# A change to a kernel

A Trainium2 kernel in raw Bass. Each change is traced through the code before it is run; then its result is given, and at the end why.

## The inputs

The reference program's inputs, by name, type and shape:

~~~text
L0_attn_x: float32 [8, 512, 128]
L0_attn_Wq: float32 [128, 1024]
L0_attn_bq: float32 [1024]
L0_attn_Wk: float32 [128, 64]
L0_attn_bk: float32 [64]
L0_attn_Wv: float32 [128, 64]
L0_attn_bv: float32 [64]
L0_attn_Wo: float32 [1024, 128]
L0_attn_bo: float32 [128]
L0_ffn_gate_w: float32 [128, 8]
L0_ffn_gate_b: float32 [8]
L0_ffn_w1: float32 [8, 128, 128]
L0_ffn_b1: float32 [8, 128]
L0_ffn_w2: float32 [8, 128, 128]
L0_ffn_b2: float32 [8, 128]
L0_ffn_w3: float32 [8, 128, 128]
L0_ffn_b3: float32 [8, 128]
~~~

## The kernel

This version passes the check below. Parts that the changes do not touch are left out, as marked.

~~~python
from contextlib import ExitStack
import concourse.bass as bass
from concourse import mybir
F32 = mybir.dt.float32
F32R = mybir.dt.float32r
ALU = mybir.AluOpType
ACT = mybir.ActivationFunctionType
AX = mybir.AxisListType
P = 128
EPS = 1e-5
def wait(engine, semaphore, value):
    if isinstance(value, int) and value <= 0:
        return
    engine.wait_ge(semaphore, value)
def at(start, count=1):
    return slice(start, start + count) if isinstance(start, int) else bass.ds(start, count)
def macaron_kernel(nc, x, Wq, bq, Wk, bk, Wv, bv, Wo, bo, gate_w, gate_b, w1, b1, w2, b2, w3, b3, out):
    B, S, D = x.shape
    E = gate_w.shape[1]
    DK = Wk.shape[1]
    H = Wq.shape[1] // DK
    TPB = S // P
    NT = B * TPB
    NCH = H * DK // P
    SLOT = 32
    GROUPS = B // TPB
    QUADS = H // TPB
    HPQ = H // QUADS
# ... lines 29 to 31 left out
    with ExitStack() as ctx:
        def sb(name, shape, dt=F32):
            return ctx.enter_context(nc.sbuf_tensor(name, shape, dt))
        def bank(name):
            return ctx.enter_context(nc.psum_tensor(name, [P, 512], F32))
        def sem(name):
            return ctx.enter_context(nc.semaphore(name))
# ... lines 39 to 41 left out
        whi = sb("whi", [P, 3, E, P], F32R)
        wlo = sb("wlo", [P, 3, E, P], F32R)
        wqhi = sb("wqhi", [P, H * DK], F32R)
        wqlo = sb("wqlo", [P, H * DK], F32R)
        gws = sb("gws", [P, SLOT])
        wks = sb("wks", [P, 2 * DK])
        wvs = sb("wvs", [P, DK])
        wos = sb("wos", [P, NCH, D])
        R_B1, R_B2, R_B3, R_BQ, R_BO, R_BK, ROWS = 0, E, 2 * E, 3 * E, 3 * E + NCH, 3 * E + NCH + 1, 3 * E + NCH + 2
        bcol = sb("bcol", [P, ROWS])
# ... lines 52 to 55 left out
        stats = sb("stats", [P, NT, 6])
# ... lines 57 to 62 left out
        xn = sb("xn", [P, 2, TPB, D])
# ... lines 64 to 66 left out
        gst = sb("gst", [P, GROUPS, 4])
        tm = sb("tm", [P, NT])
        indp = sb("indp", [P, NT, SLOT])
        picksT = sb("picksT", [P, 2, B, P])
        indT, wT = (picksT[:, u] for u in range(2))
        t1 = xn[:, :, :, :].rearrange("p u j d -> p u (j d)")
        t2 = sb("t2", [P, 2, S])
        wraw = [picksT[:, 0, :, :].rearrange("p b t -> p (b t)"), picksT[:, 1, :, :].rearrange("p b t -> p (b t)"),
                t2[:, :, :].rearrange("p u s -> p (u s)"), wos[:, :, :].rearrange("p c n -> p (c n)")]
        vacc = sb("vacc", [P, E, B])
        wsum = sb("wsum", [P, E])
        vv = sb("vv", [P, 2, E])
        vrep = sb("vrep", [P, TPB, SLOT])
        VB = xn[:, 1, :, :]
        wd = nc.dram_tensor("wd", [E, B, TPB, P], F32, kind="Internal").ap()
        prs = wb1[:, 0:GROUPS, :]
        lgs = wb1[:, 2, :]
        wp = wb1[:, 3:5, :].rearrange("p u s -> p (u s)").rearrange("p (t e) -> p t e", e=SLOT)
        def small(k):
            return wb1[:, 5 + k // 2, 256 * (k % 2):256 * (k % 2 + 1)].rearrange("p (t e) -> p t e", e=E)
        pt, ta, tb, oh1, oh2, wtok = (small(k) for k in range(6))
        brow = wb1[0:ROWS, 4, 0:P]
        QA = sb("QA", [P, QUADS, HPQ, S], F32R)
        QB = sb("QB", [P, QUADS, HPQ, S], F32R)
        XA = sb("XA", [P, 2, S], F32R)
# ... lines 92 to 101 left out
        OT = sb("OT_xnT", [P, NCH, S])
# ... lines 103 to 105 left out
        xaT = t1[:, 1, :]
        yT = t2[:, 1, :]
        rzb = indp[:, :, :].rearrange("p t e -> p (t e)").rearrange("p (u s) -> p u s", s=S)
        Vn = t2[:, 0, 0:TPB * DK].rearrange("p (j d) -> p j d", j=TPB)
        zc = t2[0:HPQ * 16, 0, TPB * DK:TPB * DK + S // 16]
        rc = t2[0:HPQ * 16, 0, TPB * DK + S // 16:TPB * DK + 2 * S // 16]
        OZ = wb1
        xh = QB[:, 0:2, :, :].rearrange("p u h s -> p (u h) s")
        xl = QB[:, 2:4, :, :].rearrange("p u h s -> p (u h) s")
        def xnT(f, b):
            return PT[:, b % PD, :] if f else OT[:, b, :]
        h1h, h1l, h2h, h2l = (QA[:, k, 0:2, :] for k in range(4))
        psS = [bank("psS0"), bank("psS1")]
        psP = [bank("psP0"), bank("psP1")]
        psO = [bank("psO0"), bank("psO1")]
        X0, X1 = psX = [bank("psX0"), bank("psX1")]
        update_banks = psS + psP + psO
# ... lines 123 to 128 stand in the diff
        s_rows = sem("bias_rows_loaded")
        s_gb = sem("gate_bias_loaded")
        s_zero = sem("zeroed")
        s_id0 = sem("ident_zeroed")
        s_id = sem("ident_ready")
        s_bt = sem("bias_transposed")
        s_bc = sem("bias_columns")
        s_nb3 = sem("negated_b3")
        s_stats = sem("token_stats")
        s_ln = sem("ln_chain")
        s_var = sem("variance_ready")
        s_std = sem("std_ready")
        def ffn_sems(f):
# ... lines 142 to 147 left out
            return {n: sem(f"f{f}_{n}") for n in names}
        F = [ffn_sems(0), ffn_sems(1)]
        s_axn = sem("a_xn_done")
        s_x0f, s_x0d = sem("x0_filled"), sem("x0_drained")
        s_x1f, s_x1d = sem("x1_filled"), sem("x1_drained")
        s_khi = sem("k_high")
        s_ksw, s_vhi, s_vsw = sem("keys_switched"), sem("values_high"), sem("values_switched")
        s_qhi = sem("q_high")
        s_qdup = sem("q_high_copied")
        s_s, s_max = sem("scores_for_max"), sem("max_done")
        s_mrow = sem("max_row_placed")
        s_st, s_exp, s_pv = sem("scoresT_done"), sem("exp_done"), sem("pv_done")
        s_xal = sem("xa_low")
        s_lop, s_lod = sem("exp_low_by_pool"), sem("exp_low_by_dve")
        s_oz = sem("head_taken")
        s_zc, s_rc, s_rzd, s_rzb = sem("sums_spread"), sem("reciprocals"), sem("reciprocals_written"), sem("reciprocals_back")
        s_sc = sem("quad_scaled")
        s_out = sem("out_written")
        s_pads = sem("pads_zeroed")
        s_u, s_uc = sem("update_added"), sem("update_copied")
        block = ctx.enter_context(nc.Block())
        X0_START, X0_PER_B = 6, 10
        X1_PER_B = 7
        def x0_use(b, idx):
            return X0_START + X0_PER_B * b + idx
        def x1_use(b, idx):
            return X1_PER_B * b + idx
        def x0_of_q(b, i, ch):
            if i >= 2:
                return x0_use(b, 2 * (i - 2) + ch)
# ... lines 178 to 183 stand in the diff
            return 3 if isinstance(b, int) and b == 0 else x0_use(b - 1, 5)
        def x1_of_xt(b):
            return 0 if isinstance(b, int) and b == 0 else x1_use(b - 1, 3)
        def x1_of_mt(b, i):
            first, last = (isinstance(b, int) and b == e for e in (0, B - 1))
# ... lines 189 to 197 left out
        def side_steps(i, n, has_prev, has_next):
# ... lines 199 to 226 left out
            if has_prev and i == 1:
                todo += {0: [("out", 0)], 1: [("out", 1)], 2: [("out", 2)], 3: [("out", 3)],
                         4: [("y_bias", None)], 6: [("y_back", None)], 7: [("add_y", None)]}.get(n, [])
# ... lines 230 to 234 left out
        def gate_steps(f):
            part = [("stats", b) for b in range(TPB)]
            if f == 0:
# ... lines 238 to 251 stand in the diff
            with engine.Fori(1, B - 1) as b:
                body(b, True, True)
            body(B - 1, True, False)
        @block.sync
        def _(sp):
# ... lines 257 to 263 left out
            for c in range(2):
                sp.dma_start(brow[R_BK:R_BK + 1, DK * c:DK * (c + 1)], bk.rearrange("(c p) -> c p", p=DK)).then_inc(s_rows, 16)
# ... lines 266 to 271 left out
            for k, a in enumerate((w1, w2, w3)):
                sp.dma_start(wraw[k].rearrange("p (e o) -> p e o", e=E), a.rearrange("e d o -> d e o")).then_inc(s_wf, 16)
            sp.dma_start(wraw[3], Wq).then_inc(s_wf, 16)
            for c in range(2):
                sp.dma_start(wks[:, DK * c:DK * (c + 1)], Wk).then_inc(s_wa, 16)
            sp.dma_start(wvs[:, :], Wv).then_inc(s_wa, 16)
# ... lines 278 to 332 left out
            for b in range(B):
                sp.wait_ge(F[1]["x_updated"], b + 1)
# ... lines 335 to 337 left out
        def _(pool):
# ... lines 339 to 342 left out
            def q_copy(b, i, ch):
                wait(pool, s_qhi, 2 * (QUADS * b + i) + ch + 1)
                q = QA[0:DK, i, 2 * ch:2 * ch + 2, :].bitcast(F32)
                one = ones[0:DK, 0:1].unsqueeze(2).to_broadcast([DK, 2, S])
                pool.tensor_tensor(QB[0:DK, i, 2 * ch:2 * ch + 2, :], q, one, ALU.mult).then_inc(s_qdup, 1)
            def exp_low(b, i, n):
                N = STEPS * (QUADS * b + i) + n
                pool.wait_ge(s_exp, N + 1)
                pool.tensor_tensor(Pl[:, n % PD, :], PT[:, n % PD, :], Ph[:, n % PD, :].bitcast(F32), ALU.subtract
                                   ).then_inc(s_lop, 1)
            def xa_low(b):
# ... lines 354 to 360 stand in the diff
            def gate(f):
                s = F[f]
                for stage, arg in gate_steps(f):
                    if stage == "turn":
# ... lines 365 to 367 left out
                        pool.wait_ge(s["xnT_ready"], arg + 1)
                        pool.tensor_tensor(xl[:, arg, :], xnT(f, arg), xh[:, arg, :].bitcast(F32), ALU.subtract
                                           ).then_inc(s["x_low"], 1)
# ... lines 371 to 375 left out
            def experts(f):
                s = F[f]
                def split2(e, m):
                    pool.wait_ge(s["h2_high"], m + 1)
                    pool.tensor_tensor(h2l[:, e % 2, :], t2[:, e % 2, :], h2h[:, e % 2, :].bitcast(F32), ALU.subtract
                                       ).then_inc(s["h2_ready"], 1)
# ... lines 382 to 386 left out
            def add_update(b):
                pool.wait_ge(s_uc, b)
# ... lines 389 to 398 stand in the diff
                        q_copy(0, i, ch)
                def body(b, has_prev, has_next):
# ... lines 401 to 410 left out
            pool.wait_ge(s_bt, 1)
# ... lines 412 to 418 left out
        @block.tensor
        def _(pe):
# ... lines 421 to 426 stand in the diff
                    pe.wait_ge(s["xn_done"], TPB * (b + 1))
                    wait(pe, s["xnT_ready"], b - 1)
                    for j in range(TPB):
                        mm = pe.transpose(psS[b % 2][:, P * j:P * (j + 1)], xn[:, b % 2, j, :], ident[:, :])
                    mm.then_inc(s["xn_transposed"], 1)
                def logits(b):
                    if f == 0 and b == 0:
                        pe.wait_ge(s_gb, 16 * (1 + TPB))
                    pe.wait_ge(s["xnT_ready"], b + 1)
                    q = b % TPB
                    pe.matmul(psO[b // TPB][SLOT * q:SLOT * (q + 1), :], gws[:, :], xnT(f, b), start=True, stop=True
                              ).then_inc(s["logits_done"], 1)
                pending = None
                for stage, arg in gate_steps(f):
                    if stage == "turn":
                        if f == 1 and arg == 0:
                            pe.wait_ge(s_oz, H * B)
                        turn_x(arg)
# ... lines 445 to 451 stand in the diff
                        pe.wait_ge(s["probs_ready"], arg + 1)
                        if f == 1 and arg == 1:
                            pe.wait_ge(s_x1d, X1_ALL)
# ... lines 455 to 460 stand in the diff
                    elif stage == "out":
                        for k in arg:
# ... lines 463 to 471 stand in the diff
                        q = b % TPB
                        mm = pe.transpose(banks[b // TPB][:, P * q:P * (q + 1)],
                                          src[:, TPB * b:TPB * (b + 1), :].rearrange("p t e -> p (t e)"), ident[:, :])
                        if q == TPB - 1:
                            mm.then_inc(s["picks_transposed"], 1)
                pe.matmul(psX[0][:, 0:NT * E], ones[:, :], wtok[:, :, :].rearrange("p t e -> p (t e)"), start=True, stop=True
# ... lines 478 to 518 stand in the diff
                body(B - 1, False)
            def update(f):
                s = F[f]
                pe.wait_ge(s["v_ready"], 1)
# ... lines 523 to 537 stand in the diff
                for j in range(TPB):
                    mm = pe.transpose(X1[:, P * j:P * (j + 1)], xn[:, 0, j, :], ident[:, :])
                mm.then_inc(s_x1f, 1)
            def k_proj(b):
                wait(pe, s_x1d, x1_of_xt(b) + 1)
# ... lines 543 to 561 stand in the diff
                    wait(pe, s_x0d, x0_of_q(b, i, 2 * k // STEPS) + 1)
                if k == 0:
# ... lines 564 to 567 left out
                pe.matmul(psS[k % 2][:, :], QA[:, i, h, P * j:P * (j + 1)], (KAn if i == 0 else KA)[:, :], start=True, stop=True
# ... lines 569 to 602 left out
            def out_proj(b, k):
# ... lines 604 to 607 left out
                for c in (2 * k, 2 * k + 1):
                    mm = pe.matmul(X1[:, :], wos[:, c, :], OT[:, c, :], start=(c == 0), stop=(c == NCH - 1))
                if c == NCH - 1:
                    mm.then_inc(s_x1f, 1)
            def y_back(b):
                wait(pe, s_x1d, x1_of_yt(b))
                for j in range(TPB):
                    mm = pe.transpose(X1[:, P * j:P * (j + 1)], yT[:, P * j:P * (j + 1)], ident[:, :])
# ... lines 616 to 636 stand in the diff
                            late = before(b, i, n, LAG) if n >= LAG or i or has_prev else None
                            if late and n == 0:
# ... lines 639 to 666 left out
            gate(1)
            experts(1)
# ... lines 669 to 674 stand in the diff
                dst = wqhi[:, :] if k == 3 else whi[:, k, :, :].rearrange("p e o -> p (e o)")
                act.copy(dst, wraw[k]).then_inc(s_wh, 1)
            def root(k):
                act.wait_ge(s_var, k + 1)
                act.activation(std[:, PARTS[k]], var[:, PARTS[k]], ACT.Sqrt).then_inc(s_std, 1)
            def gate(f):
                s = F[f]
                for stage, arg in gate_steps(f):
                    if stage == "turn":
                        act.wait_ge(s["xn_transposed"], arg + 1)
                        if f == 1:
                            wait(act, s["x_low"], arg - PD + 1)
                            wait(act, s["logits_done"], arg - PD + 1)
# ... lines 688 to 696 stand in the diff
                                       ).then_inc(s["gate_exp"], 1)
                    elif stage == "end_head":
                        take_head(B - 1, QUADS - 1, HPQ - 1)
# ... lines 700 to 707 stand in the diff
                for g in range(GROUPS):
                    act.wait_ge(s["picks_transposed"], GROUPS + g + 1)
# ... lines 710 to 743 stand in the diff
                body(B - 1, False)
            def x_turned(b):
                wait(act, s_x1f, x1_of_xt(b) + 1)
                if not (isinstance(b, int) and b == 0):
                    act.wait_ge(s_x0f, x0_of_q(b - 1, QUADS - 1, 1) + 1)
                act.copy(XA[:, 0, :], X1[:, :])
                act.copy(xaT, X1[:, :]).then_inc(s_x1d, 1)
            def k_high(b):
                wait(act, s_x0f, x0_of_k(b) + 1)
                wait(act, s_ksw, b)
                if not (isinstance(b, int) and b == 0):
                    act.wait_ge(s_s, STEPS * (QUADS * (b - 1) + 1))
                act.activation(KAn[:, :], X0[:, :], ACT.Identity, bias=bcol[:, R_BK:R_BK + 1]).then_inc(s_khi, 1)
            def q_high(b, i, ch):
# ... lines 758 to 765 stand in the diff
                N = STEPS * (QUADS * b + i) + n
                act.wait_ge(s_st, N + 1)
                wait(act, s_pv, N - PD + 1)
                act.activation(PT[:, n % PD, :], psP[n % 2][:, :], ACT.Exp, scale=SCALE)
                act.activation(Ph[:, n % PD, :], psP[n % 2][:, :], ACT.Exp, scale=SCALE).then_inc(s_exp, 1)
            def take_head(b, i, h):
                act.wait_ge(s_pv, TPB * (H * b + HPQ * i + h + 1))
                wait(act, s_sc, QUADS * b + i - 1)
                act.copy(OZ[:, HPQ * (i % 2) + h, :], psO[h % 2][:, :]).then_inc(s_oz, 1)
            def y_bias(b):
                wait(act, s_x1f, x1_of_op(b) + 1)
                act.activation(yT, X1[:, :], ACT.Identity, bias=bcol[:, R_BO:R_BO + 1]).then_inc(s_x1d, 1)
            def copy_update(b):
# ... lines 779 to 791 stand in the diff
                            root(3)
                        q_high(0, i, ch)
# ... lines 794 to 817 left out
        def _(dve):
# ... lines 819 to 828 left out
            dve.tensor_copy(KB[DK:P, :], lgs[DK:P, :]).then_inc(s_zero, 1)
            dve.wait_ge(s_zero, 2)
            dve.tensor_copy(KB[DK:DK + 1, :], prs[0:1, 0, :]).then_inc(s_zero, 1)
            ln_count = [0]
            def ln_link(ins):
                ln_count[0] += 1
                ins.then_inc(s_ln, 1)
                dve.wait_ge(s_ln, ln_count[0])
            def tile_stats(b):
                for j in range(TPB):
                    ins = dve.bn_stats(stats[:, at(TPB * b + j), :].rearrange("p o k -> p (o k)"),
                                       xs[:, at(TPB * b + j), :].rearrange("p o d -> p (o d)"))
                return ins
            def moments(k):
                t = PARTS[k]
                ln_link(dve.tensor_tensor(mean[:, t], stats[:, t, 1], stats[:, t, 4], ALU.add))
                ln_link(dve.tensor_tensor(mdif[:, t], stats[:, t, 1], stats[:, t, 4], ALU.subtract))
                ln_link(dve.tensor_tensor(var[:, t], stats[:, t, 2], stats[:, t, 5], ALU.add))
                ln_link(dve.tensor_tensor(sq[:, t], mdif[:, t], mdif[:, t], ALU.mult))
                ln_link(dve.tensor_scalar(var[:, t], var[:, t], 1.0 / D, EPS, ALU.mult, ALU.add))
# ... lines 849 to 854 stand in the diff
            def gate(f):
                s = F[f]
                count = [0]
                def link(ins):
                    count[0] += 1
                    ins.then_inc(s["gate_chain"], 1)
                    dve.wait_ge(s["gate_chain"], count[0])
                def normal(b):
                    wait(dve, s["xn_transposed"], b - 1)
                    for j in range(TPB):
                        t = TPB * b + j
                        dve.tensor_scalar(xn[:, b % 2, j, :], xs[:, t, :], mean[:, t:t + 1], rstd[:, t:t + 1],
                                          ALU.subtract, ALU.mult).then_inc(s["xn_done"], 1)
                def bias(g):
# ... lines 869 to 874 left out
                def probs(g):
# ... lines 876 to 878 left out
                def choose(g0, g1):
                    n = TPB * TPB
                    for g in range(g0, g1):
# ... lines 882 to 884 left out
                        for q in range(TPB):
                            ins = dve.tensor_copy(dst[:, q], src[:, q])
# ... lines 887 to 903 left out
                    ins = dve.tensor_copy(wp[:, t, 0:E], wtok[:, t, :])
                    if g1 == GROUPS:
                        ins.then_inc(s["picked"], 1)
                for stage, arg in gate_steps(f):
                    if stage == "stats":
# ... lines 909 to 912 left out
                        ins = tile_stats(arg)
                    elif stage == "moments":
                        if f == 0 or arg == 5:
                            ins.then_inc(s_stats, 1)
# ... lines 917 to 919 left out
                        moments(arg)
                    elif stage == "root":
                        invert(arg)
                    elif stage == "turn":
                        normal(arg)
                    elif stage == "bias":
# ... lines 926 to 931 stand in the diff
                        exp_low(B - 1, QUADS - 1, STEPS - 1)
                    elif stage == "reciprocals":
                        reciprocals(B - 1, QUADS - 1)
                    elif stage == "scale":
                        scale(B - 1, QUADS - 1, arg)
                    elif stage == "add_y":
                        add_y(B - 1)
                if f == 0:
                    dve.wait_ge(s_wl, 1)
                else:
                    dve.wait_ge(s["x_low"], B)
                for g in range(GROUPS):
                    dve.wait_ge(s["picks_transposed"], g + 1)
                    dve.tensor_copy(indT[:, TPB * g:TPB * (g + 1), :].rearrange("p b t -> p (b t)"), psS[g][:, :]
                                    ).then_inc(s["indT_ready"], 1)
                dve.wait_ge(s["picks_transposed"], 2 * GROUPS + 1)
                dve.tensor_reduce(wsum[:, :], psX[0][:, 0:NT * E].rearrange("p (t e) -> p e t", e=E), AX.X, ALU.add
                                  ).then_inc(s["wsum_done"], 1)
            def experts(f):
                s = F[f]
                if f == 0:
# ... lines 953 to 972 stand in the diff
                                                 op1=ALU.mult, accum_out=vacc[:, e, at(b)]
                                                 ).then_inc(s["l3_bank_free"], 1)
# ... lines 975 to 981 left out
            def update(f):
                s = F[f]
                count = [0]
                def link(ins):
                    count[0] += 1
                    ins.then_inc(s["v_chain"], 1)
                    dve.wait_ge(s["v_chain"], count[0])
                dve.wait_ge(s["l3_bank_free"], 2 + B * E)
# ... lines 990 to 997 left out
                for j in range(TPB):
                    ins = dve.tensor_copy(VB[SLOT * j:SLOT * (j + 1), j, :], psX[0][SLOT * j:SLOT * (j + 1), 0:P])
                ins.then_inc(s["VB_ready"], 1)
                for b in range(1 if f == 0 else B):
                    dve.wait_ge(s["update_done"], b + 1)
                    xb = xs[:, TPB * b:TPB * (b + 1), :].rearrange("p j d -> p (j d)")
                    dve.tensor_tensor(xb, xb, update_banks[b % len(update_banks)][:, :], ALU.add).then_inc(s["x_updated"], 1)
            def x_normal(b):
                wait(dve, s_x1f, 0 if isinstance(b, int) and b == 0 else x1_of_xt(b - 1) + 1)
                for j in range(TPB):
                    t = at(TPB * b + j)
                    ins = dve.tensor_scalar(xn[:, 0, j, :], xs[:, t, :].rearrange("p o d -> p (o d)"), mean[:, t], rstd[:, t],
                                            ALU.subtract, ALU.mult)
                ins.then_inc(s_axn, 1)
            def k_low(b):
                dve.wait_ge(s_khi, b + 1)
                dve.scalar_tensor_tensor(out=KBn, in0=X0[0:DK, :], scalar=bcol[0:DK, R_BK:R_BK + 1], in1=KAn[0:DK, :],
                                         op0=ALU.add, op1=ALU.subtract).then_inc(s_x0d, 1)
# ... lines 1016 to 1028 stand in the diff
                    ins.then_inc(s_x0d, 1)
            def row_max(b, i, k):
                dve.wait_ge(s_s, STEPS * (QUADS * b + i) + k + 1)
                dve.tensor_reduce(mx[:, i % 2, k:k + 1], psS[k % 2][:, :], AX.X, ALU.max).then_inc(s_max, 1)
# ... lines 1033 to 1036 left out
            def switch_keys(b):
                wait(dve, s_st, H * TPB * b)
                wait(dve, s_x0d, x0_of_k(b) + 1)
                dve.tensor_copy(KA[:, :], KAn[:, :])
                dve.tensor_copy(KB[0:DK, :], KBn).then_inc(s_ksw, 1)
            def switch_values(b):
                wait(dve, s_pv, H * TPB * b)
                wait(dve, s_x0d, x0_of_v(b) + 1)
                for u in (0, 2):
                    ins = dve.tensor_copy(Vh[:, :, u, :], Vn)
                ins.then_inc(s_vhi, 1)
                dve.wait_ge(s_vhi, b + 1)
                for u in (0, 2):
                    ins = dve.tensor_tensor(Vl[:, :, u, :], Vn, Vh[:, :, u, :].bitcast(F32), ALU.subtract)
                ins.then_inc(s_vsw, 1)
# ... lines 1052 to 1056 left out
            def reciprocals(b, i):
# ... lines 1058 to 1061 left out
            def scale(b, i, par):
# ... lines 1063 to 1068 left out
                rows = slice(DK * par, DK * (par + 1))
                ins = dve.tensor_tensor(OT[rows, 2 * i:2 * i + 2, :], OZ[rows, slot + par:slot + HPQ:2, :], rzb[rows, :, :],
                                        ALU.mult)
                if par == 1:
                    ins.then_inc(s_sc, 1)
            def add_y(b):
# ... lines 1075 to 1077 left out
            def attention():
                dve.wait_ge(F[0]["x_updated"], 1)
                tile_stats(0).then_inc(s_stats, 1)
                dve.wait_ge(s_stats, 3)
                moments(2)
                invert(2)
                x_normal(0)
                def updated_stats(b):
                    dve.wait_ge(s_u, b)
                    return tile_stats(b)
                for b in range(1, TPB):
# ... lines 1089 to 1112 stand in the diff
                switch_keys(0)
                invert(3)
                for r in range(2):
# ... lines 1116 to 1176 left out
~~~

## The check

Each version is built for the chip and then run in the instruction-level simulator with its race detector on. The run must end, and the outputs must be finite and agree with the reference within bounds. A version can fail by a data race, a semaphore race, a deadlock, NaN or inf, wrong values, a read of memory that it has not written, or a refusal by the build. The simulator fills memory that was never written with NaN and refuses most reads of bytes that still belong to an earlier tile. The race detector takes semaphore waits and drains, with what follows from them, as order. Queue order serves between TensorE's matmuls and transposes, except in the row-tile case below; on another engine it does not order a compute instruction's write after an earlier compute instruction's read, whatever the distance. It also counts as data races, when nothing orders them, two engines on one PSUM bank and 32-partition quadrant, reads included; two matmuls from different row tiles of one tiling mode into one bank and quadrant; and two Pool instructions in which different Q7 cores both read or both write the same 16 partitions, the cores being counted from each operand's start partition. A wait on an engine's compute instruction covers its earlier compute instructions. Most reads of SBUF or PSUM bytes last written under another tensor's name are refused, padding included.

## Change 1, to the kernel above

~~~diff
--- before.py
+++ after.py
@@ -123,6 +123,7 @@
         s_x = [sem(f"x_loaded{b}") for b in range(B)]
         s_wf = sem("split_weights_loaded")
         s_wh = sem("weights_high")
+        s_whd = sem("weights_high_by_dve")
         s_wl = sem("weights_low")
         s_wa = sem("attn_weights_loaded")
         s_wo = sem("Wo_loaded")
@@ -178,6 +179,10 @@
             if isinstance(b, int) and b == 0:
                 return 1 + 3 * i + ch
             return x0_use(b - 1, 6 + 2 * i + ch)
+        def x0_bank(use):
+            if isinstance(use, int) and use < X0_START:
+                return (X0, X0, psP[0], psO[1], psP[1], psO[0])[use]
+            return X0
         def x0_of_k(b):
             return 0 if isinstance(b, int) and b == 0 else x0_use(b - 1, 4)
         def x0_of_v(b):
@@ -238,14 +243,16 @@
                 return (part + [("moments", 0), ("root", 0)] + [("turn", b) for b in range(TPB)] +
                         [("stats", b) for b in range(TPB, B)] + [("moments", 1), ("root", 1)] +
                         [("turn", TPB), ("turn", TPB + 1), ("weights", 0), ("bias", 0), ("turn", TPB + 2),
-                         ("turn", TPB + 3), ("exp", 0), ("weights", 1), ("bias", 1), ("exp", 1),
-                         ("weights", 2), ("probs", 0), ("probs", 1), ("choose", (0, GROUPS))])
+                         ("turn", TPB + 3), ("exp", 0), ("weights", 1), ("weights", 2), ("layer1", 0), ("bias", 1),
+                         ("exp", 1), ("layer1", 1), ("probs", 0), ("probs", 1), ("layer2", 0), ("layer1", 2), ("layer2", 1),
+                         ("layer1", 3), ("choose", (0, GROUPS))])
             return ([("moments", 4), ("end_exp_low", None), ("root", 4), ("end_weigh", None), ("end_head", None)] +
-                    [("turn", 0), ("out", (0, 1, 2)), ("turn", 1), ("turn", 2), ("reciprocals", None)] +
-                    [("turn", b) for b in range(3, B - 1)] +
-                    [("bias", 0), ("scale", 0), ("scale", 1), ("out", (3,)), ("exp", 0), ("y_bias", None), ("probs", 0), ("y_back", None), ("add_y", None),
-                     ("stats", B - 1), ("moments", 5), ("root", 5), ("turn", B - 1), ("choose", (0, 1)),
-                     ("bias", 1), ("exp", 1), ("probs", 1), ("choose", (1, 2))])
+                    [("turn", b) for b in range(3)] + [("reciprocals", None)] + [("turn", b) for b in range(3, B - 1)] +
+                    [("bias", 0), ("out", (0, 1, 2)), ("exp", 0), ("scale", 0), ("scale", 1), ("probs", 0), ("out", (3,)),
+                     ("choose", (0, 1)), ("y_bias", None), ("y_back", None), ("add_y", None),
+                     ("stats", B - 1), ("moments", 5), ("root", 5), ("turn", B - 1), ("layer1", 0), ("bias", 1), ("exp", 1),
+                     ("layer1", 1), ("probs", 1), ("layer2", 0), ("layer1", 2), ("layer2", 1), ("layer1", 3),
+                     ("choose", (1, 2))])
         PARTS = [slice(0, NT // 2), slice(NT // 2, NT), slice(0, TPB), slice(TPB, NT), slice(0, NT - TPB), slice(NT - TPB, NT)]
         def bodies(engine, body):
             body(0, False, True)
@@ -354,7 +361,10 @@
                 wait(pool, s_x1d, x1_of_xt(b) + 1)
                 pool.tensor_tensor(XA[:, 1, :], xaT, XA[:, 0, :].bitcast(F32), ALU.subtract).then_inc(s_xal, 1)
             def weight_low(k):
-                pool.wait_ge(s_wh, k + 1)
+                if k in (0, 3):
+                    pool.wait_ge(s_wh, 1 + k // 3)
+                else:
+                    pool.wait_ge(s_whd, k)
                 hi, lo = (wqhi[:, :], wqlo[:, :]) if k == 3 else (
                     t[:, k, :, :].rearrange("p e o -> p (e o)") for t in (whi, wlo))
                 pool.tensor_tensor(lo, wraw[k], hi.bitcast(F32), ALU.subtract).then_inc(s_wl, 1)
@@ -389,10 +399,10 @@
                 xb = xs[:, TPB * b:TPB * (b + 1), :].rearrange("p j d -> p (j d)")
                 pool.tensor_tensor(xb, xb, wb1[:, b - 1, :], ALU.add).then_inc(s_u, 1)
             def attention():
-                for b in range(1, B - 2):
+                for b in range(1, TPB):
                     add_update(b)
                 xa_low(0)
-                for b in range(B - 2, B):
+                for b in range(TPB, B):
                     add_update(b)
                 for i in range(2):
                     for ch in range(2):
@@ -421,6 +431,22 @@
             pe.wait_ge(s_id, 1)
             pe.wait_ge(s_rows, 16 * 7)
             pe.transpose(psP[0][:, 0:ROWS], brow[:, :], ident[0:ROWS, 0:ROWS]).then_inc(s_bt, 1)
+            def product(out, layer, e, high, low):
+                pe.matmul(out, whi[:, layer, e, :], high, start=True, stop=False)
+                pe.matmul(out, whi[:, layer, e, :], low, start=False, stop=False)
+                return pe.matmul(out, wlo[:, layer, e, :], high, start=False, stop=True)
+            def layer1(s, e, m, b):
+                wait(pe, s["relu1_done"], m - 1)
+                product(psS[e % 2][:, :], 0, e, xh[:, at(b), :].rearrange("p o s -> p (o s)"),
+                        xl[:, at(b), :].rearrange("p o s -> p (o s)")).then_inc(s["l1_done"], 1)
+            def layer2(s, e, m):
+                pe.wait_ge(s["h1_ready"], m + 1)
+                wait(pe, s["relu2_done"], m - 1)
+                product(psP[e % 2][:, :], 1, e, h1h[:, e % 2, :], h1l[:, e % 2, :]).then_inc(s["l2_done"], 1)
+            def layer3(s, e, m):
+                pe.wait_ge(s["h2_ready"], m + 1)
+                pe.wait_ge(s["l3_bank_free"], m + 1)
+                product(psO[e % 2][:, :], 2, e, h2h[:, e % 2, :], h2l[:, e % 2, :]).then_inc(s["l3_done"], 1)
             def gate(f):
                 s = F[f]
                 def turn_x(b):
@@ -445,7 +471,7 @@
                         if pending is not None:
                             logits(pending)
                         pending = arg
-                    elif pending is not None and stage in ("bias", "weights", "stats", "out", "reciprocals"):
+                    elif pending is not None and stage in ("bias", "weights", "stats", "reciprocals"):
                         logits(pending)
                         pending = None
                     if stage == "probs":
@@ -455,6 +481,20 @@
                         for j in range(TPB):
                             mm = pe.transpose(psX[arg][:, P * j:P * (j + 1)], prs[:, arg, P * j:P * (j + 1)], ident[:, :])
                         mm.then_inc(s["probs_transposed"], 1)
+                    elif stage == "layer1":
+                        if arg == 0:
+                            pe.wait_ge(s["x_low"], 1)
+                            if f == 0:
+                                pe.wait_ge(s_wl, 1)
+                        if arg < 2:
+                            pe.wait_ge(s["xnT_ready"], B - 1 + arg)
+                        layer1(s, arg, arg, 0)
+                    elif stage == "layer2":
+                        if f == 0:
+                            pe.wait_ge(s_wl, 2)
+                            if arg == 0:
+                                pe.wait_ge(s_bc, 1)
+                        layer2(s, arg, arg)
                     elif stage == "end_weigh":
                         for n in range(STEPS - LAG, STEPS):
                             weigh(B - 1, QUADS - 1, n)
@@ -463,9 +503,8 @@
                             out_proj(B - 1, k)
                     elif stage == "y_back":
                         y_back(B - 1)
-                if f == 0:
-                    pe.wait_ge(s_bc, 1)
-                pe.wait_ge(s["xnT_ready"], B)
+                pe.wait_ge(s["relu1_done"], 4)
+                pe.wait_ge(s["relu2_done"], 2)
                 pe.wait_ge(s["picked"], 1)
                 for src, banks in ((indp, psS), (wp, psP)):
                     for b in range(B):
@@ -478,41 +517,19 @@
                           ).then_inc(s["picks_transposed"], 1)
             def experts(f):
                 s = F[f]
-                def product(out, layer, e, high, low):
-                    pe.matmul(out, whi[:, layer, e, :], high, start=True, stop=False)
-                    pe.matmul(out, whi[:, layer, e, :], low, start=False, stop=False)
-                    return pe.matmul(out, wlo[:, layer, e, :], high, start=False, stop=True)
-                def layer1(e, m, b):
-                    wait(pe, s["relu1_done"], m - 1)
-                    product(psS[e % 2][:, :], 0, e, xh[:, at(b), :].rearrange("p o s -> p (o s)"),
-                            xl[:, at(b), :].rearrange("p o s -> p (o s)")).then_inc(s["l1_done"], 1)
-                def layer2(e, m):
-                    pe.wait_ge(s["h1_ready"], m + 1)
-                    wait(pe, s["relu2_done"], m - 1)
-                    product(psP[e % 2][:, :], 1, e, h1h[:, e % 2, :], h1l[:, e % 2, :]).then_inc(s["l2_done"], 1)
-                def layer3(e, m):
-                    pe.wait_ge(s["h2_ready"], m + 1)
-                    pe.wait_ge(s["l3_bank_free"], m + 1)
-                    product(psO[e % 2][:, :], 2, e, h2h[:, e % 2, :], h2l[:, e % 2, :]).then_inc(s["l3_done"], 1)
                 if f == 0:
                     pe.wait_ge(s_wl, 3)
                 pe.wait_ge(s["x_low"], B)
                 pe.wait_ge(s["indT_ready"], GROUPS)
                 pe.wait_ge(s["wT_ready"], GROUPS)
-                layer1(0, 0, 0)
-                layer1(1, 1, 0)
-                layer2(0, 0)
-                layer1(2, 2, 0)
-                layer2(1, 1)
-                layer1(3, 3, 0)
                 def body(b, has_next):
                     for e in range(E):
                         m = E * b + e
                         if e + 4 < E or has_next:
-                            layer1((e + 4) % E, m + 4, b if e + 4 < E else b + 1)
+                            layer1(s, (e + 4) % E, m + 4, b if e + 4 < E else b + 1)
                         if e + 2 < E or has_next:
-                            layer2((e + 2) % E, m + 2)
-                        layer3(e, m)
+                            layer2(s, (e + 2) % E, m + 2)
+                        layer3(s, e, m)
                 body(0, True)
                 with pe.Fori(1, B - 1) as b:
                     body(b, True)
@@ -523,15 +540,18 @@
                 pe.wait_ge(s["wsum_done"], 1)
                 pe.transpose(psX[0][:, 0:P], vrep[:, :, :].rearrange("p j e -> p (j e)"), ident[:, :]).then_inc(s["v_transposed"], 1)
                 pe.wait_ge(s["VB_ready"], 1)
-                for b in range(B):
-                    bank = update_banks[b % len(update_banks)]
-                    if f == 0 and b >= len(update_banks):
-                        pe.wait_ge(s["x_updated"], 1)
-                        wait(pe, s_uc, b - len(update_banks))
-                    elif f == 1:
-                        wait(pe, s["x_updated"], b + 1 - len(update_banks))
-                    pe.matmul(bank[:, :], indT[:, b, :], VB.rearrange("p j d -> p (j d)"), start=True, stop=True
-                              ).then_inc(s["update_done"], 1)
+                for b in range(B - 3 if f == 0 else B):
+                    apply_update(f, b)
+            def apply_update(f, b):
+                s = F[f]
+                bank = update_banks[b % len(update_banks)]
+                if f == 0 and b >= len(update_banks):
+                    pe.wait_ge(s["x_updated"], 1)
+                    wait(pe, s_uc, b - len(update_banks))
+                elif f == 1:
+                    wait(pe, s["x_updated"], b + 1 - len(update_banks))
+                pe.matmul(bank[:, :], indT[:, b, :], VB.rearrange("p j d -> p (j d)"), start=True, stop=True
+                          ).then_inc(s["update_done"], 1)
             def x_turn(b):
                 pe.wait_ge(s_axn, b + 1)
                 wait(pe, s_x1d, x1_of_xt(b))
@@ -543,19 +563,23 @@
                 wait(pe, s_x0d, x0_of_k(b))
                 pe.matmul(X0[:, :], wks[:, :], xaT, start=True, stop=True).then_inc(s_x0f, 1)
             def v_proj(b):
-                wait(pe, s_x0d, x0_of_v(b))
+                bank = x0_bank(x0_of_v(b))
+                if bank is X0:
+                    wait(pe, s_x0d, x0_of_v(b))
                 for j in range(TPB):
-                    mm = pe.matmul(X0[:, DK * j:DK * (j + 1)], xaT[:, P * j:P * (j + 1)], wvs[:, :], start=True, stop=True)
+                    mm = pe.matmul(bank[:, DK * j:DK * (j + 1)], xaT[:, P * j:P * (j + 1)], wvs[:, :], start=True, stop=True)
                 mm.then_inc(s_x0f, 1)
             def q_proj(b, i, ch):
                 c = 2 * i + ch
-                wait(pe, s_x0d, x0_of_q(b, i, ch))
+                bank = x0_bank(x0_of_q(b, i, ch))
+                if bank is X0:
+                    wait(pe, s_x0d, x0_of_q(b, i, ch))
                 if ch == 0:
                     pe.wait_ge(s_xal, b + 1)
                 cols = slice(P * c, P * (c + 1))
-                pe.matmul(X0[:, :], wqhi[:, cols], XA[:, 0, :], start=True, stop=False)
-                pe.matmul(X0[:, :], wqhi[:, cols], XA[:, 1, :], start=False, stop=False)
-                pe.matmul(X0[:, :], wqlo[:, cols], XA[:, 0, :], start=False, stop=True).then_inc(s_x0f, 1)
+                pe.matmul(bank[:, :], wqhi[:, cols], XA[:, 0, :], start=True, stop=False)
+                pe.matmul(bank[:, :], wqhi[:, cols], XA[:, 1, :], start=False, stop=False)
+                pe.matmul(bank[:, :], wqlo[:, cols], XA[:, 0, :], start=False, stop=True).then_inc(s_x0f, 1)
             def scores_for_max(b, i, k):
                 g = QUADS * b + i
                 if k in (0, STEPS // 2):
@@ -616,21 +640,25 @@
                 mm.then_inc(s_x1f, 1)
             def attention():
                 pe.wait_ge(s_wa, 16 * 4)
+                x_turn(0)
+                apply_update(0, B - 3)
+                apply_update(0, B - 2)
+                k_proj(0)
+                apply_update(0, B - 1)
                 pe.wait_ge(s_wl, 4)
-                x_turn(0)
-                k_proj(0)
                 q_proj(0, 0, 0)
                 pe.wait_ge(s_uc, B - 1)
+                q_proj(0, 0, 1)
                 for k in range(STEPS):
                     scores_for_max(0, 0, k)
-                    if k == 2:
-                        q_proj(0, 0, 1)
-                    elif k == 9:
+                    if k == 1:
+                        q_proj(0, 1, 0)
+                    elif k == 3:
                         v_proj(0)
-                    elif k == 11:
-                        q_proj(0, 1, 0)
+                    elif k == 5:
+                        q_proj(0, 1, 1)
                 turn_max(0, 0)
-                q_proj(0, 1, 1)
+                pe.wait_ge(s_x0d, X0_START)
                 def body(b, has_prev, has_next):
                     for i in range(QUADS):
                         for n in range(STEPS):
@@ -669,6 +697,19 @@
             update(1)
         @block.scalar
         def _(act):
+            def relu1(s, e, m):
+                act.wait_ge(s["l1_done"], m + 1)
+                wait(act, s["h1_ready"], m - 1)
+                act.activation(t1[:, e % 2, :], psS[e % 2][:, :], ACT.Relu, bias=bcol[:, R_B1 + e:R_B1 + e + 1]
+                               ).then_inc(s["relu1_done"], 1)
+            def relu2(s, e, m):
+                act.wait_ge(s["l2_done"], m + 1)
+                wait(act, s["h2_ready"], m - 1)
+                act.activation(t2[:, e % 2, :], psP[e % 2][:, :], ACT.Relu, bias=bcol[:, R_B2 + e:R_B2 + e + 1]
+                               ).then_inc(s["relu2_done"], 1)
+                wait(act, s["l3_done"], m - 1)
+                act.wait_ge(s["relu2_done"], m + 1)
+                act.copy(h2h[:, e % 2, :], t2[:, e % 2, :]).then_inc(s["h2_high"], 1)
             def weight_high(k):
                 if k == 0:
                     act.wait_ge(s_wf, 64)
@@ -688,9 +729,21 @@
                         act.copy(xh[:, arg, :], psS[arg % 2][:, :])
                         act.copy(xnT(f, arg), psS[arg % 2][:, :]).then_inc(s["xnT_ready"], 1)
                     elif stage == "weights":
-                        weight_high(arg)
+                        if arg == 0:
+                            weight_high(0)
+                    elif stage == "layer1":
+                        if arg == 0:
+                            act.wait_ge(s["xn_transposed"], B)
+                        relu1(s, arg, arg)
+                    elif stage == "layer2":
+                        if f == 0 and arg == 0:
+                            act.wait_ge(s_wl, 3)
+                        relu2(s, arg, arg)
                     elif stage == "root":
                         root(arg)
+                        if f == 0 and arg == 0:
+                            act.wait_ge(s_bt, 1)
+                            act.copy(bcol[:, :], psP[0][:, 0:ROWS]).then_inc(s_bc, 1)
                     elif stage == "exp":
                         act.wait_ge(s["logits_biased"], arg + 1)
                         act.activation(prs[:, arg, :], lgs, ACT.Exp, bias=gst[:, arg, 0:1], accum_out=gst[:, arg, 1:2]
@@ -700,8 +753,6 @@
                     elif stage == "y_bias":
                         y_bias(B - 1)
                 if f == 0:
-                    act.wait_ge(s_bt, 1)
-                    act.copy(bcol[:, :], psP[0][:, 0:ROWS]).then_inc(s_bc, 1)
                     act.wait_ge(s_wl, 2)
                 else:
                     act.wait_ge(s["x_low"], B)
@@ -710,34 +761,13 @@
                     act.copy(wT[:, TPB * g:TPB * (g + 1), :].rearrange("p b t -> p (b t)"), psP[g][:, :]).then_inc(s["wT_ready"], 1)
             def experts(f):
                 s = F[f]
-                if f == 0:
-                    act.wait_ge(s_wl, 3)
-                def relu1(e, m):
-                    act.wait_ge(s["l1_done"], m + 1)
-                    wait(act, s["h1_ready"], m - 1)
-                    act.activation(t1[:, e % 2, :], psS[e % 2][:, :], ACT.Relu, bias=bcol[:, R_B1 + e:R_B1 + e + 1]
-                                   ).then_inc(s["relu1_done"], 1)
-                def relu2(e, m):
-                    act.wait_ge(s["l2_done"], m + 1)
-                    wait(act, s["h2_ready"], m - 1)
-                    act.activation(t2[:, e % 2, :], psP[e % 2][:, :], ACT.Relu, bias=bcol[:, R_B2 + e:R_B2 + e + 1]
-                                   ).then_inc(s["relu2_done"], 1)
-                    wait(act, s["l3_done"], m - 1)
-                    act.wait_ge(s["relu2_done"], m + 1)
-                    act.copy(h2h[:, e % 2, :], t2[:, e % 2, :]).then_inc(s["h2_high"], 1)
-                relu1(0, 0)
-                relu1(1, 1)
-                relu2(0, 0)
-                relu1(2, 2)
-                relu2(1, 1)
-                relu1(3, 3)
                 def body(b, has_next):
                     for e in range(E):
                         m = E * b + e
                         if e + 4 < E or has_next:
-                            relu1((e + 4) % E, m + 4)
+                            relu1(s, (e + 4) % E, m + 4)
                         if e + 2 < E or has_next:
-                            relu2((e + 2) % E, m + 2)
+                            relu2(s, (e + 2) % E, m + 2)
                 body(0, True)
                 with act.Fori(1, B - 1) as b:
                     body(b, True)
@@ -758,8 +788,9 @@
                 c = 2 * i + ch
                 wait(act, s_x0f, x0_of_q(b, i, ch) + 1)
                 wait(act, s_st, STEPS * (QUADS * b + i - QUADS + 1))
+                bank = x0_bank(x0_of_q(b, i, ch))
                 for r in range(2):
-                    ins = act.activation(QA[0:DK, i, 2 * ch + r, :], X0[DK * r:DK * (r + 1), :], ACT.Identity,
+                    ins = act.activation(QA[0:DK, i, 2 * ch + r, :], bank[DK * r:DK * (r + 1), :], ACT.Identity,
                                          bias=bcol[DK * r:DK * (r + 1), R_BQ + c:R_BQ + c + 1])
                 ins.then_inc(s_qhi, 1)
             def exponent(b, i, n):
@@ -779,13 +810,15 @@
                 act.wait_ge(F[0]["update_done"], b + 1)
                 act.copy(wb1[:, b - 1, :], update_banks[b % len(update_banks)][:, :]).then_inc(s_uc, 1)
             def attention():
-                for b in range(1, TPB):
-                    copy_update(b)
+                copy_update(1)
                 root(2)
-                for b in range(TPB, B):
+                for b in range(2, B - 3):
                     copy_update(b)
                 x_turned(0)
+                copy_update(B - 3)
+                copy_update(B - 2)
                 k_high(0)
+                copy_update(B - 1)
                 for i in range(2):
                     for ch in range(2):
                         if i == 1 and ch == 1:
@@ -849,6 +882,13 @@
                 ln_link(dve.tensor_scalar(mean[:, t], mean[:, t], 0.5, None, ALU.mult))
                 dve.scalar_tensor_tensor(out=var[:, t], in0=sq[:, t], scalar=0.25, in1=var[:, t], op0=ALU.mult, op1=ALU.add
                                          ).then_inc(s_var, 1)
+            def split1(s, e, m):
+                dve.wait_ge(s["relu1_done"], m + 1)
+                wait(dve, s["l2_done"], m - 1)
+                dve.tensor_copy(h1h[:, e % 2, :], t1[:, e % 2, :]).then_inc(s["h1_high"], 1)
+                dve.wait_ge(s["h1_high"], m + 1)
+                dve.tensor_tensor(h1l[:, e % 2, :], t1[:, e % 2, :], h1h[:, e % 2, :].bitcast(F32), ALU.subtract
+                                  ).then_inc(s["h1_ready"], 1)
             def invert(k):
                 dve.wait_ge(s_std, k + 1)
                 ln_link(dve.reciprocal(rstd[:, PARTS[k]], std[:, PARTS[k]]))
@@ -926,6 +966,11 @@
                         bias(arg)
                     elif stage == "probs":
                         probs(arg)
+                    elif stage == "weights" and arg:
+                        dve.wait_ge(s_wf, 64)
+                        dve.tensor_copy(whi[:, arg, :, :].rearrange("p e o -> p (e o)"), wraw[arg]).then_inc(s_whd, 1)
+                    elif stage == "layer1" and arg < 2:
+                        split1(s, arg, arg)
                     elif stage == "choose":
                         choose(*arg)
                     elif stage == "end_exp_low":
@@ -953,20 +998,13 @@
                     dve.wait_ge(s_bc, 1)
                 dve.tensor_scalar(nb3[:, :], bcol[:, R_B3:R_B3 + E], -1.0, None, ALU.mult).then_inc(s["l3_bank_free"], 2)
                 dve.wait_ge(s["l3_bank_free"], 2)
-                def split1(e, m):
-                    dve.wait_ge(s["relu1_done"], m + 1)
-                    wait(dve, s["l2_done"], m - 1)
-                    dve.tensor_copy(h1h[:, e % 2, :], t1[:, e % 2, :]).then_inc(s["h1_high"], 1)
-                    dve.wait_ge(s["h1_high"], m + 1)
-                    dve.tensor_tensor(h1l[:, e % 2, :], t1[:, e % 2, :], h1h[:, e % 2, :].bitcast(F32), ALU.subtract
-                                      ).then_inc(s["h1_ready"], 1)
-                for m in range(4):
-                    split1(m, m)
+                for m in range(2, 4):
+                    split1(s, m, m)
                 def body(b, slot, last):
                     dve.wait_ge(s["wb_loaded"], 16 * b + 16)
                     for e in range(E):
                         if e + 4 < E or not last:
-                            split1((e + 4) % E, E * b + e + 4)
+                            split1(s, (e + 4) % E, E * b + e + 4)
                         dve.wait_ge(s["l3_done"], E * b + e + 1)
                         z = psO[e % 2][:, :]
                         dve.scalar_tensor_tensor(out=z, in0=z, scalar=nb3[:, e:e + 1], in1=wbs[slot][:, e, :], op0=ALU.max,
@@ -1016,13 +1054,13 @@
             def v_bias(b):
                 wait(dve, s_x0f, x0_of_v(b) + 1)
                 wait(dve, s_vsw, b)
-                dve.tensor_tensor(Vn, X0[:, 0:TPB * DK].rearrange("p (j d) -> p j d", j=TPB),
+                dve.tensor_tensor(Vn, x0_bank(x0_of_v(b))[:, 0:TPB * DK].rearrange("p (j d) -> p j d", j=TPB),
                                   bvb[:, :].unsqueeze(1).to_broadcast([P, TPB, DK]), ALU.add).then_inc(s_x0d, 1)
             def q_low(b, i, ch, r):
                 c = 2 * i + ch
                 wait(dve, s_qhi, 2 * (QUADS * b + i) + ch + 1)
                 rows = slice(DK * r, DK * (r + 1))
-                ins = dve.scalar_tensor_tensor(out=QA[DK:2 * DK, i, 2 * ch + r, :], in0=X0[rows, :],
+                ins = dve.scalar_tensor_tensor(out=QA[DK:2 * DK, i, 2 * ch + r, :], in0=x0_bank(x0_of_q(b, i, ch))[rows, :],
                                                scalar=bcol[rows, R_BQ + c:R_BQ + c + 1], in1=QA[0:DK, i, 2 * ch + r, :],
                                                op0=ALU.add, op1=ALU.subtract)
                 if r == 1:
@@ -1089,24 +1127,23 @@
                     updated_stats(b)
                 k_low(0)
                 updated_stats(TPB)
-                updated_stats(TPB + 1)
                 for r in range(2):
                     q_low(0, 0, 0, r)
                 for k in range(STEPS):
                     row_max(0, 0, k)
-                    if k == 2:
-                        updated_stats(TPB + 2)
-                    elif k == 3:
+                    if k == 1:
                         for r in range(2):
                             q_low(0, 0, 1, r)
-                    elif k == 5:
+                    elif k in (3, 4):
+                        updated_stats(TPB + k - 2)
+                    elif k == 6:
                         updated_stats(TPB + 3).then_inc(s_stats, 1)
-                    elif k == 6:
+                    elif k == 7:
                         dve.wait_ge(s_stats, 4)
                         moments(3)
-                    elif k == 10:
+                    elif k == 9:
                         v_bias(0)
-                    elif k == 13:
+                    elif k == 11:
                         for r in range(2):
                             q_low(0, 1, 0, r)
                 max_turned(0, 0)
~~~

### Trace

1. Hunks in order.
- Semaphore `s_whd` is added.
- `x0_bank(use)` maps uses 0 to 5 to X0, X0, psP0, psO1, psP1, psO0.
- `gate_steps` gains "layer1" and "layer2", and moves "out", "scale" and "choose".
- Pool: `weight_low` waits on `s_wh` or `s_whd`, and `xa_low(0)` moves earlier among the updates.
- PE: `product` and `layer1..3` are hoisted. The first layers run in the gate, and `experts` loses its preamble.
- PE: `update(0)` stops at `B - 3`. `attention` runs the last three updates around `x_turn(0)` and `k_proj(0)`. The projections change bank and place.
- ACT: `relu1` and `relu2` are hoisted, weights 1 and 2 go to DVE, the `bcol` copy is earlier, and `x_turned(0)` moves ahead of `copy_update(B - 3)`.
- DVE: `split1` is hoisted, it does two weight casts, `v_bias` and `q_low` read through `x0_bank`, and the stats are re-timed.

2. Shapes. The 512-column banks with four 128-token pieces give S=512, TPB=4 and D=128. `small(k)` holds 256 = NT*E, and `xh` views 2*HPQ batches. B=8, GROUPS=2, NT=32, E=8, QUADS=4, HPQ=4 and STEPS=16 fit all of these.

3. Weights at f=0. ACT increments `s_wh` for k=0 and then k=3, and Pool waits for 1 and 2. DVE increments `s_whd` for k=1 and 2, and Pool waits for 1 and 2. DVE waits `s_wf` 64 before reading `wraw`. `relu2` writes t2, which is `wraw[2]`. Can it overtake the low split? No: `act.wait_ge(s_wl, 3)` stands before it.

4. Layer 1 in the gate. `relu1` writes t1, which is xn. ACT first waits `xn_transposed` 8, so every turn has read xn. PE writes psS0 after `xnT_ready` 7 and psS1 after 8, so the turns' copies out of those banks are done. `layer1` 2 and 3 wait for `relu1_done` 1 and 2.

5. Layer 2 in the gate. psP0 first held the bias transpose. PE waits `s_bc` 1 before writing there, and ACT's `bcol` copy precedes that. `relu1(2)` needs `h1_ready` 1 and `relu1(3)` needs 2. DVE makes both at "layer1" 0 and 1, so experts can start `split1` at m=2. Before reusing psS and psP for the picks, PE waits `relu1_done` 4 and `relu2_done` 2. No cycle appears.

6. Gate at f=1. `logits(7)` is pending across "layer1" 0 and is flushed at ("bias", 1) on PE. DVE's `split1(0)` needs only `relu1_done` 1, which does not depend on that flush. `choose(0,1)` now comes before `add_y`, while `scale` reads rzb, which lives in indp. A later waited DVE `link` would cover the scales; the opening lines of `choose` are left out, so nothing is rested on this place.

7. New projection order. PE's `s_x0f` counts are k=1, q(0,0,0)=2, q(0,0,1)=3, q(0,1,0)=4, v=5 and q(0,1,1)=6. `x0_of_v(0)` is still 3, so `v_bias` waits for 4, and q(0,1,0) meets that. Does `v_bias` read psO1 too early? It runs after `row_max(0, 0, 9)`, which waited `s_s` 10. PE issued scores k=9 after `v_proj` at k=3, and a wait on an engine's compute instruction covers its earlier compute instructions. The bytes are ready. `q_high(0,1,0)` waits for 5, which exceeds its own 4.

8. Banks of those projections. PE waits `s_uc` 7 before q(0,0,1), so psP0, psP1, psO0 and psO1 have been emptied of updates. `pe.wait_ge(s_x0d, X0_START)` asks for 6 drains before scoresT and pv take psP and psO. DVE gives k, q000, q001, v, q010 and q011, which is six.

9. Deferred updates. `update(0)` on PE issues b=0..4. Then `attention` issues `x_turn(0)`, `apply_update(0, 5)` into psO1, `apply_update(0, 6)` into psS0, `k_proj(0)` and `apply_update(0, 7)` into psS1. Each update has `VB.rearrange("p j d -> p (j d)")` as its moving operand, and `VB = xn[:, 1, :, :]`.
The question is who writes xn[:, 1] in this window. `t1 = xn[:, :, :, :].rearrange("p u j d -> p u (j d)")` and `xaT = t1[:, 1, :]`, so xaT is exactly VB: 512 fp32 in each partition. `x_turned(0)` ends with `act.copy(xaT, X1[:, :])`.

10. What kept them apart before. ACT ran `copy_update(b)` for b up to 7 ahead of `x_turned(0)`, so it had waited `update_done` 8, and every reader of VB had finished. The new order is copy_update(1), root(2), copy_update(2..4), `x_turned(0)`, copy_update(5), and so on. ACT therefore reaches the xaT write having waited only `update_done` 5 and `s_x1f` 1. The `s_x1f` increment sits on the transposes ahead of `apply_update(0, 5)`. The `s_x0f` wait is skipped for b=0.

11. Is update 5 or 6 ordered with that write from the other side? `apply_update(0, 5)` has no wait at f=0, because 5 < 6. `apply_update(0, 6)` waits `x_updated` 1 and `s_uc` 0. Neither waits for `s_x1d`. So ACT's write of xn[:, 1] and PE's reads of it in updates 5 and 6 are unordered, which is a data race on SBUF. The copy to `XA[:, 0, :]` ahead of it may delay the write, but delay is not order.

12. Update 7 follows `k_proj(0)`, which reads the turned xaT. The printed `act.wait_ge(F[0]["update_done"], b + 1)` for b=5 and 6 comes after the write. Update 7 is thus issued after xaT was needed, and its VB operand already holds the turned x. Batch 7 of x would get a wrong update, with finite values, even if updates 5 and 6 won.

13. Remaining places. `x_normal(0)` writes only xn[:, 0] and does not touch VB. `xa_low(0)` waits `s_x1d` 1. `updated_stats` covers 4, then 5 and 6 at k=3 and 4, then 7 at k=6 ahead of `s_stats` 4. PE's `k_proj` needs `s_x1d` 1, which ACT gives before it needs update 5, so no deadlock arises.

14. Weighing. The gate phase appears sound and the run should reach attention. There the unordered xaT write against updates 5 and 6 holds on every schedule and comes before the wrong values of update 7 can be compared. The forecast is a data race reported between ACT's write of xn[:, 1] and PE's update matmuls.

Verdict before the run: it fails with a data race (chance of passing: 4 in 100).

### Result

The version failed with a data race.

~~~text
RaceCondition: Single-core race (core 0)
WRITE(xn) without proper synchronization with prior op READ(xn) which is PE instruction #654, but this WRITE is only synchronized with PE instructions through #652.
Prior Instruction I-1534 :  PE Matmult wait:S[f0_x_updated]>=1 out=[dt.float32@psS0_set:[[512, 128], [1, 512]]] in=[dt.float32@xn_set+512:[[1024, 128], [1, 512]], dt.float32@picksT_set+768:[[2048, 128], [1, 128]]] start_tensor_calc=True stop_tensor_calc=True tile_size=(128, 128) tile_position=(0, 0)  update:S[f0_update_done]++1
Current Instruction I-4835 : ACT TensorCopy out=[dt.float32@xn_set+512:[[1024, 128], [1, 512]]] in=[dt.float32@psX1_set:[[512, 128], [1, 512]]]  update:S[x1_drained]++1
~~~

## Trying a fix

Steps 9 to 12 found this. The message's ACT write at xn+512 is the `xaT` copy; PE #654, reading xn+512, picksT+768 and filling psS0, is update 6. All updates must read VB before that copy, including update 7, and ACT must wait for `update_done` B.

~~~diff
--- before.py
+++ after.py
@@ -644,6 +644,6 @@
                 apply_update(0, B - 3)
                 apply_update(0, B - 2)
+                apply_update(0, B - 1)
                 k_proj(0)
-                apply_update(0, B - 1)
                 pe.wait_ge(s_wl, 4)
                 q_proj(0, 0, 0)
@@ -815,4 +815,5 @@
                 for b in range(2, B - 3):
                     copy_update(b)
+                act.wait_ge(F[0]["update_done"], B)
                 x_turned(0)
                 copy_update(B - 3)
~~~

Update 7 now precedes `k_proj(0)`, and ACT writes `xaT` only after all eight VB readers. No cycle appears: updates 6 and 7 need only `x_updated` 1 and `s_uc` 1, both supplied earlier. The updates still follow `x_turn(0)`, and their bank copies stay deferred. The remaining risk is a second fault in the moved gate layers, the `choose` order or the projections, whose left-out lines cannot be fully counted; the printed waits cover the visible pairs. Chance of passing: 82 in 100.

The patched version passed the check.

The pass confirms that with both edits the check finds no fault; neither edit was tested alone, and the patched version was not run on a chip. The patch cures the fault. It gives up running updates 5 and 6 beside `x_turned(0)`, and its wait also holds the `XA[:, 0, :]` copy, which does not write VB. "ACT must wait for `update_done` B" is too strong: were `x_turn(0)` issued after all the updates, the printed `s_x1f` wait in `x_turned(0)` would cover them too.

## Why change 1 failed

The deciding rule is the check's: a write needs a wait that covers another engine's earlier read. The Trainium skill's overview page also says that engines run independently and synchronize only through semaphores. Before the change, `copy_update(B - 1)` stood ahead of `x_turned(0)` and supplied that wait. A chip would be harmed: in the failing version update 7 follows `k_proj(0)`, so the code makes PE read turned x as VB (not run).

The trace in hindsight. Steps 9 to 11 decided it, and they hold. Recounting the banks (psO1, psS0, psS1), the `s_x0f` order and the six drains agrees with the code. Step 12's second fault, update 7 with a wrong operand, is absent from the patched version, where that update is issued before `k_proj(0)` and the xaT write waits for it; its values in the failing version were not run. Step 6 left one place open because the start of `choose` is not printed; the patched version's pass settles it for the simulator only.

To carry over. When matmuls are deferred past a phase boundary, list every view of their operands' bytes and find the wait that holds the next phase's first write until the deferred reads are done. Here, moving the bank-draining copies behind that write removed such a wait.
